# A change to a kernel

A Trainium2 kernel in raw Bass. Each change is traced through the code before it is run; then its result is given, and at the end why.

## The inputs

From the reference program:

~~~python
kernel_name = 'mk_gnn_preln_d4_gnn_r8_c2b613'
~~~

The reference program's inputs, by name, type and shape:

~~~text
x: float32 [1250, 512]
src: int32 [20000]
dst: int32 [20000]
edge_type_2: int32 [20000]
edge_weight: float32 [20000]
node_vec: float32 [1250]
L0_gnn_basis1: float32 [30, 512, 512]
L0_gnn_att1: float32 [2, 30]
L0_gnn_gate_w1: float32 [2, 512, 1]
L0_gnn_root1: float32 [512, 512]
L0_gnn_bias1: float32 [512]
L0_gnn_basis2: float32 [30, 512, 512]
L0_gnn_att2: float32 [2, 30]
L0_gnn_gate_w2: float32 [2, 512, 1]
L0_gnn_root2: float32 [512, 512]
L0_gnn_bias2: float32 [512]
L1_gnn_W0_1: float32 [512, 512]
L1_gnn_W1_1: float32 [512, 512]
L1_gnn_b1: float32 [512]
L1_gnn_W0_2: float32 [512, 512]
L1_gnn_W1_2: float32 [512, 512]
L1_gnn_b2: float32 [512]
L2_gnn_Ws_self: float32 [3, 512, 512]
L2_gnn_Ws_neigh: float32 [3, 512, 512]
L2_gnn_bs: float32 [3, 512]
L3_gnn_W: float32 [4, 512, 128]
L3_gnn_a: float32 [4, 256]
~~~

## The kernel

This version passes the check below. Parts that the changes do not touch are left out, as marked.

~~~python
from contextlib import ExitStack
import numpy as np
import concourse.bass as bass
from concourse import mybir
F32 = mybir.dt.float32
BF16 = mybir.dt.bfloat16
I32 = mybir.dt.int32
ALU = mybir.AluOpType
ACT = mybir.ActivationFunctionType
AX = mybir.AxisListType
NODES, H, EDGES, HEADS, LAT = 1250, 512, 20000, 4, 128
P = 125
NT = NODES // P
KT = H // 128
EC = EDGES // P
BUCKETS = NT * NT
CAP = 256
SLOTS = BUCKETS * CAP
CHUNKS = SLOTS // 128
BASES = 30
LN_EPS = 1e-5
NEG = -3.0e38
SLOPE = 0.2
RGCN0, RGCN1, CONV0, CONV1, SAGE0, SAGE1, SAGE2, GAT = range(8)
LAYERS = [RGCN0, RGCN1, CONV0, CONV1, SAGE0, SAGE1, SAGE2]
def is_rgcn(l):
    return l in (RGCN0, RGCN1)
def is_conv(l):
    return l in (CONV0, CONV1)
def is_sage(l):
    return l in (SAGE0, SAGE1, SAGE2)
def act_groups(l):
    return 3 if is_rgcn(l) else 1
def vec_groups(l):
    return 0 if l == GAT else 1
def build(nc, a, out):
    ctx = ExitStack()
    with ctx:
        def sb(name, shape, dt=F32):
            return ctx.enter_context(nc.sbuf_tensor(name, shape, dt))
        def sem(name):
            return ctx.enter_context(nc.semaphore(name))
        def scratch(name, shape, dt):
            return nc.dram_tensor(name, shape, dt, kind="Internal").ap()
        table_d = scratch("edge_table", [SLOTS, 4], F32)
        weight_d = scratch("adj_weight", [NT, P, NODES], F32)
        count_d = scratch("adj_count", [P, NT, NODES], BF16)
        typed_d = scratch("adj_typed", [P, 2, NT, NODES], BF16)
        count_rest_d = scratch("count_rest", [P, NT, NODES], BF16)
        typed_rest_d = scratch("typed_rest", [P, 2, NT, NODES], BF16)
        total_d = scratch("count_total", [P, NT, NODES], F32)
        x_d = scratch("x_resid", [3, NODES, H], F32)
        hin_d = scratch("conv_in", [NODES, H], F32)
        rows_d = scratch("gat_rows", [2, 8, NODES], F32)
        big = sb("big", [128, 12500 + NT * H])
        adj = big[:, 0:12500].bitcast(BF16).rearrange("p (r k n) -> p r k n", r=2, k=NT)
        selfs = big[:, 12500:].rearrange("p (t f) -> p t f", t=NT)
        running = big[0:P, 0:BUCKETS * EC].rearrange("p (b c) -> p b c", b=BUCKETS)
        zr = sb("zr", [128, 15360])
        parts = zr[:, :].bitcast(BF16).rearrange("p (r s k f) -> p r s k f", r=2, s=3, k=NT)
        zfull = zr[:, 0:NT * H].rearrange("p (k f) -> p k f", k=NT)
        hot = zr[0:P, 0:8000].bitcast(BF16).rearrange("p (b c) -> p b c", b=BUCKETS)
        basis_ring = zr[:, 8000:8000 + 4096].rearrange("p (n k f) -> p n k f", n=4, k=2)
        rk = zr[:, 12096:15360]
        h_all = sb("h_all", [128, NT, H])
        stage_w = h_all[:, 0:5, :].rearrange("p a b -> p (a b)")[:, 0:2500].rearrange("p (n k c) -> p n k c", n=2, k=NT)
        stage_c = h_all[:, 5:8, :].rearrange("p a b -> p (a b)")[:, 0:1250].bitcast(BF16).rearrange("p (n k c) -> p n k c", n=2, k=NT)
        wts = sb("wts", [128, 3, KT, H])
        hT = sb("hT", [128, 2, KT, P])
        bias = sb("bias", [128, 2, H])
        work = sb("work", [128, 8, H])
        zt = work[:, 0:2]
        xin = work[:, 2:4]
        hin = work[:, 4:6]
        ht_tmp = work[:, 6:8]
        onehots = work[:, :, :].rearrange("p a b -> p (a b)").bitcast(BF16)[:, 0:2 * 6 * 128].rearrange("p (n v c) -> p n v c", n=2, v=6)
        edges = sb("edges", [128, 2240])
        rec = edges[0:P, 0:640].rearrange("p (c f) -> p c f", f=4)
        slot = edges[0:P, 640:800].bitcast(I32)
        table = edges[:, 800:1600].rearrange("p (j f) -> p j f", f=4)
        iota4 = edges[:, 0:256].bitcast(BF16).rearrange("p (c j) -> p c j", j=4)
# ... lines 82 to 92 left out
        rest_row = work[:, :, :].rearrange("p a b -> p (a b)")[0:P, 1024:1024 + NODES].bitcast(BF16).rearrange("p (v c) -> p v c", v=2)
        ident = sb("ident", [128, 128])
        hT_flat = hT[:, :, :, :].rearrange("p a k c -> p (a k c)")
        diag = hT_flat[:, 0:512].rearrange("p (n c) -> p n c", n=4)
        tri = hT_flat[:, 512:640]
        ones_f = hT_flat[:, 640:768]
        rest_slab = hT_flat[0:P, 0:625].bitcast(BF16).rearrange("p (k c) -> p k c", k=NT)
        iota_c = sb("iota_c", [128, 128], BF16)
        ones_bf = sb("ones_bf", [128, EC], BF16)
        att = sb("att", [128, 2, 2 * BASES])
        gate_w = sb("gate_w", [128, 2, KT, 2])
        gates = sb("gates", [128, 2, 2])
        score_w = sb("score_w", [128, KT, 8])
        node_scale = sb("node_scale", [128, NT])
        inv_deg = sb("inv_deg", [128, NT])
        stats = sb("stats", [128, 6])
        mv = sb("mv", [128, 4])
        eps = sb("eps", [128, 1])
        fullest = sb("fullest", [128, 1])
        overflow = sb("overflow", [128, 1], I32)
        ps = ctx.enter_context(nc.psum_tensor("ps", [128, 8, 512], F32))
        const_ready = sem("const_ready")
        edge_in = sem("edge_in")
        dve_step = sem("dve_step")
        pool_step = sem("pool_step")
        totals_ready = sem("totals_ready")
        prefix_ready = sem("prefix_ready")
        slots_ready = sem("slots_ready")
        table_clear = sem("table_clear")
        scattered = sem("scattered")
        overflow_ready = sem("overflow_ready")
        raw_ready = sem("raw_ready")
        raw_step = sem("raw_step")
        chunk_hot = sem("chunk_hot")
        chunk_used = sem("chunk_used")
        row_stored = sem("row_stored")
        rest_in = sem("rest_in")
        rest_used = sem("rest_used")
        rest_out = sem("rest_out")
        rest_degree = sem("rest_degree")
        total_in = sem("total_in")
        table_in = sem("table_in")
        att_in = sem("att_in")
        basis_in = [sem(f"basis_in{n}") for n in range(4)]
# ... lines 137 to 198 left out
        work_flat = work[:, :, :].rearrange("p a b -> p (a b)")
        h_flat = h_all[:, :, :].rearrange("p a b -> p (a b)")
        wts_flat = wts[:, :, :, :].rearrange("p r k f -> p (r k f)")
        def pair_hot(m):
            def view(flat, floats):
                return flat[:, floats].bitcast(BF16).rearrange("p (v c j) -> p v c j", c=128, j=4)
            if m % 3 < 2:
                hots = view(work_flat, slice(1536 * (m % 3), 1536 * (m % 3 + 1)))
                return [hots[:, v] for v in range(6)], hots[:, 0:2], hots[:, 2:6]
            nodes = view(h_flat, slice(8 * H, 9 * H))
            coefs = view(work_flat, slice(3072, 4096))
            return [nodes[:, v] for v in range(2)] + [coefs[:, v] for v in range(4)], nodes, coefs
        def slab(n):
            return big[0:P, 5 * NODES + NODES * (n % 4):5 * NODES + NODES * (n % 4 + 1)]
        bucket = rk[0:P, 1600:1760]
        totals = rk[0:P, 1760:1860]
        before = rk[0:P, 1860:1960]
        rank = rk[0:P, 1960:2120]
        high = rk[0:P, 2120:2280]
        first_stats = rk[0:P, 2280:2280 + 6 * NT].rearrange("p (t v) -> p t v", v=6)
        first_mv = rk[0:P, 2340:2340 + 4 * NT].rearrange("p (t v) -> p t v", v=4)
        hh = zr[:, 0:NT * HEADS * (LAT + 1)].rearrange("p (t h f) -> p t h f", t=NT, h=HEADS)
        z0 = NT * HEADS * (LAT + 1)
        ad_rows = zr[:, z0:z0 + 4 * NODES].rearrange("p (h c) -> p h c", h=HEADS)
        neg_t = zr[:, z0 + 4 * NODES:z0 + 6 * NODES].rearrange("p (n c) -> p n c", n=2)
        attn_t = zr[:, z0 + 6 * NODES:z0 + 8 * NODES].rearrange("p (n c) -> p n c", n=2)
        hT_gat = zr[:, 10360:10360 + H * NT * P // 128].rearrange("p (t k c) -> p t k c", t=NT, k=KT)
        type1_in = zr[0:P, 7680:7680 + 5 * NODES].bitcast(BF16).rearrange("p (k n) -> p k n", k=NT)
        pos_t = h_flat[:, 0:3 * NODES].rearrange("p (n c) -> p n c", n=3)
        total_row = h_flat[0:P, 3 * NODES:4 * NODES]
        head_rows = wts_flat[:, 0:4 * NODES].rearrange("p (n v c) -> p n v c", n=2, v=2)
        top_rows = wts_flat[0:2 * NT, 4 * NODES:4 * NODES + 2 * P].rearrange("p (n c) -> p n c", n=2)
        score_rows = wts[0:8, 1].rearrange("p k f -> p (k f)")[:, 0:NODES]
        neg_vec = work_flat[0:P, 8 * H - NODES:8 * H]
        max_t = edges[0:P, 0:NODES].rearrange("p (k c) -> p k c", k=NT)
        a_both = work[:, 0:2, :]
# ... lines 235 to 240 left out
        def hT_tile(g):
            return hT[:, g % 2] if g < NT * GAT else hT_gat[:, g - NT * GAT]
        TOP_ROWS_AT = 3
        def vector_neg(i):
            return i >= (HEADS - 2) * NT and i % 2 == 1
        def top_bank(h):
            return 3 if h in (1, 2) else 7
        block = ctx.enter_context(nc.Block())
        def overflowed(eng):
            eng.wait_ge(overflow_ready, 1)
            return eng.value_load(overflow[0:1, 0:1], min_val=0, max_val=1)
        def rest_tiles_before(l):
            return NT * sum(not is_conv(m) for m in range(l))
        def rest_before(l):
            n = NT * sum(2 if is_rgcn(m) else 1 if is_sage(m) else 0 for m in range(l))
            return n + (NT if l > SAGE0 else 0)
        def rows(ap2d, t):
            return ap2d[t * P:(t + 1) * P, :]
        def z_before(l, kind):
            return NT * sum(kind(m) for m in range(l))
        def agg_before(l):
            return NT * l
        def splits_before(l):
            return NT * sum(2 if is_rgcn(m) else 1 if is_sage(m) else 0 for m in range(l))
        def loads_before(l):
            return sum(4 if is_rgcn(m) or m == GAT else 3 for m in range(l))
        def wait_tiles(eng, n):
            if n <= NT * GAT:
                eng.wait_ge(zvec_mm, n)
            else:
                eng.wait_ge(zact_mm, z_before(GAT, act_groups) + n - NT * GAT)
        FIRST_BASIS2 = 38
        BEFORE_Z = 16
        EARLY = BEFORE_Z + 3 * (NT - 1)
        TABLE_AT = EARLY - 5
        FIRST_STD = 46
        NBAS = 2 * BASES
        @block.sync
        def _(sp):
            sp.dma_start(rk[0:P, 0:160].bitcast(I32), a["src"].rearrange("(p c) -> p c", p=P)).then_inc(edge_in, 16)
            sp.dma_start(rk[0:P, 160:320].bitcast(I32), a["dst"].rearrange("(p c) -> p c", p=P)).then_inc(edge_in, 16)
            sp.dma_start(rk[0:P, 320:480].bitcast(I32), a["edge_type_2"].rearrange("(p c) -> p c", p=P)).then_inc(edge_in, 16)
            sp.dma_start(rk[0:P, 480:640], a["edge_weight"].rearrange("(p c) -> p c", p=P)).then_inc(edge_in, 16)
            def load_basis2(n):
                b, kh = divmod(n, 2)
                buffers = 4 if n < EARLY else 2
                if n >= buffers:
                    sp.wait_ge(basis2_used, n - buffers + 1)
                sp.dma_start(early_ring[:, n % 4] if n < EARLY else basis2_ring[:, n % 2],
                             a["L0_gnn_basis2"][b].rearrange("(k p) f -> p k f", p=128)[:, 2 * kh:2 * kh + 2, :]
                             ).then_inc(basis2_in[n % 4], 16)
            for n in range(NBAS):
                kh, b = divmod(n, BASES)
                if n == 8:
                    sp.dma_start(h_all[0:P], a["x"].rearrange("(t p) f -> p t f", p=P)).then_inc(first_x_in, 16)
                if n >= 4:
                    sp.wait_ge(basis_used, n - 3)
                sp.dma_start(basis_ring[:, n % 4],
                             a["L0_gnn_basis1"][b].rearrange("(k p) f -> p k f", p=128)[:, 2 * kh:2 * kh + 2, :]
                             ).then_inc(basis_in[n % 4], 16)
                if n == FIRST_BASIS2:
                    sp.wait_ge(slots_ready, 1)
                if FIRST_BASIS2 <= n < FIRST_BASIS2 + BEFORE_Z:
                    load_basis2(n - FIRST_BASIS2)
            general = overflowed(sp)
            for n in range(BEFORE_Z, EARLY):
                if n == TABLE_AT:
                    sp.wait_ge(scattered, 16 * EC)
                    with sp.If(general == 0):
                        sp.dma_start(table, table_d.rearrange("(p j) f -> p j f", p=128)).then_inc(table_in, 16)
                load_basis2(n)
            with sp.If(general == 0):
                for qd in range(NT):
                    sp.wait_ge(pair_act, 5 * (qd + 1))
                    sp.dma_start(weight_d[qd], stage_w[0:P, qd % 2].rearrange("p k c -> p (k c)")).then_inc(stage_out[qd % 2], 16)
                    sp.dma_start(count_d[:, qd, :], stage_c[0:P, qd % 2].rearrange("p k c -> p (k c)")).then_inc(stage_out[qd % 2], 16)
                for n in range(2):
                    sp.wait_ge(stage_out[n], 16 * NT)
            with sp.Else():
                for n, name in enumerate(("src", "dst", "edge_type_2")):
                    sp.dma_start(raw_in[:, n * EC:(n + 1) * EC].bitcast(I32), a[name].rearrange("(p c) -> p c", p=P)).then_inc(raw_ready, 16)
                sp.dma_start(raw_in[:, 3 * EC:], a["edge_weight"].rearrange("(p c) -> p c", p=P)).then_inc(raw_ready, 16)
                with sp.Fori(0, NT) as qd:
                    sp.wait_ge(pair_typed, 5 * qd + 6)
                    sp.dma_start(weight_d[bass.ds(qd, 1)].rearrange("o p n -> p (o n)"), stage_w[0:P, 0].rearrange("p k c -> p (k c)")).then_inc(row_stored, 16)
                    sp.dma_start(total_d[:, bass.ds(qd, 1), :].rearrange("p o n -> p (o n)"), stage_w[0:P, 1].rearrange("p k c -> p (k c)")).then_inc(row_stored, 16)
                    sp.dma_start(count_d[:, bass.ds(qd, 1), :].rearrange("p o n -> p (o n)"), stage_c[0:P, 0].rearrange("p k c -> p (k c)")).then_inc(row_stored, 16)
                    sp.dma_start(count_rest_d[:, bass.ds(qd, 1), :].rearrange("p o n -> p (o n)"), stage_c[0:P, 1].rearrange("p k c -> p (k c)")).then_inc(row_stored, 16)
                    for r in range(2):
                        sp.dma_start(typed_rest_d[:, r, bass.ds(qd, 1), :].rearrange("p o n -> p (o n)"), rest_row[:, r, :]).then_inc(row_stored, 16)
                sp.wait_ge(row_stored, 96 * NT)
            def load_rests(l, src):
                wait_tiles(sp, NT * (l + 1))
                rels = 2 if is_rgcn(l) else 1
                for n in range(NT * rels if l != SAGE0 else 2 * NT):
                    t, r = divmod(n % NT if l == SAGE0 else n, rels)
                    if rest_before(l) + n:
                        sp.wait_ge(rest_used, rest_before(l) + n)
                    sp.dma_start(rest_slab, src(r, t)).then_inc(rest_in, 16)
            def typed_rest(r, t):
                return typed_rest_d[:, r, :, t * P:(t + 1) * P]
            def count_rest(r, t):
                return count_rest_d[:, t, :].rearrange("p (k c) -> p k c", k=NT)
# ... lines 344 to 372 left out
            def load_head_rows(h):
                sp.wait_ge(top_row, h + 1)
                sp.dma_start(rows_d[1].rearrange("(v h) (t c) -> h v t c", v=2, t=NT)[h], top_rows[:, h % 2, :]).then_inc(rows_stored, 16)
                sp.wait_ge(rows_stored, 16 * (h + 2))
                if h >= 2:
                    sp.wait_ge(expd, NT * (h - 1))
                for v in range(2):
                    sp.dma_start(head_rows[:, h % 2, v, :], rows_d[1, 4 * v + h].partition_broadcast(128)).then_inc(headrow_in[h % 2], 16)
# ... lines 381 to 396 left out
        def _(pool):
            pool.dma_start(att[:, 0, :], a["L0_gnn_att1"].rearrange("r b -> (r b)").partition_broadcast(128)).then_inc(att_in, 16)
            pool.dma_start(att[:, 1, :], a["L0_gnn_att2"].rearrange("r b -> (r b)").partition_broadcast(128)).then_inc(att_in, 16)
            pool.memset(ident[:, :], 0.0).then_inc(pool_step, 1)
            pool.memset(tri[:, :], 1.0).then_inc(pool_step, 1)
            pool.memset(ones_bf[:, :], 1.0).then_inc(const_ready, 1)
            pool.memset(ones_f, 1.0).then_inc(const_ready, 1)
            pool.memset(eps[:, :], LN_EPS).then_inc(const_ready, 1)
            pool.iota(iota_c[:, :], [[1, 128]], base=0, channel_multiplier=0,
                      allow_small_or_imprecise_dtypes=True).then_inc(const_ready, 1)
            pool.memset(table, -1.0).then_inc(pool_step, 1)
            pool.wait_ge(pool_step, 3)
            pool.affine_select(out=ident[:, :], in_=ident[:, :], compare_op=ALU.not_equal, fill=1.0,
                               base=0, pattern=[[-1, 128]], channel_multiplier=1).then_inc(const_ready, 1)
            pool.affine_select(out=tri[:, :], in_=tri[:, :], compare_op=ALU.is_gt, fill=0.0,
                               base=0, pattern=[[1, 128]], channel_multiplier=-1).then_inc(const_ready, 1)
            pool.dma_start(table_d.rearrange("(p j) f -> p j f", p=128), table).then_inc(table_clear, 16)
            def load_layer(l):
                if is_rgcn(l):
# ... lines 416 to 434 left out
            def load_x(q, src):
                if q >= 2:
                    pool.wait_ge(x_ready, q - 1)
                    pool.wait_ge(x_stored[q % 2], 16 * ((q - 2) // 2 + 1))
                pool.dma_start(xin[0:P, q % 2], src).then_inc(x_in[q % 2], 16)
# ... lines 440 to 442 left out
            pool.wait_ge(table_clear, 16)
            pool.wait_ge(slots_ready, 1)
            for c in range(EC):
                pool.indirect_dma_start(table_d, bass.IndirectOffsetOnAxis(slot[:, c:c + 1], 0), rec[:, c, :], None,
                                        bounds_check=SLOTS - 1, oob_is_err=False).then_inc(scattered, 16)
            for l in LAYERS:
                wait_tiles(pool, NT * (l + 1))
# ... lines 450 to 460 left out
                    def load(t):
                        load_x(NT * blk + t, rows(a["x"] if blk == 0 else x_d[blk - 1], t))
                        if l == CONV1:
                            pool.dma_start(hin[0:P, t % 2], rows(hin_d, t)).then_inc(hin_in[t % 2], 16)
# ... lines 465 to 470 left out
                        if l == RGCN1:
                            pool.wait_ge(h_ready, NT * (l + 1) + t + 1)
                            pool.dma_start(rows(hin_d, t), h_all[0:P, t]).then_inc(hin_stored, 16)
                        if t + 2 < NT:
                            load(t + 2)
                    if l == RGCN1:
                        pool.wait_ge(hin_stored, 16 * NT)
            pool.wait_ge(x_stored[0], 16 * 15)
            pool.wait_ge(x_stored[1], 16 * 15)
            pool.dma_start(selfs[0:P], x_d[2].rearrange("(t p) f -> p t f", p=P)).then_inc(x3_in, 16)
            pool.wait_ge(agg_mm, agg_before(GAT))
            pool.memset(hh[:, :, :, LAT:LAT + 1], 1.0).then_inc(gat_in, 1)
        @block.tensor
        def _(pe):
            pe.wait_ge(const_ready, 6)
            def prefix_product():
                pe.wait_ge(totals_ready, 1)
                pe.matmul(ps[0:P, 4, 0:BUCKETS], lhsT=tri[0:P, 0:P], rhs=totals, start=True, stop=True)
                pe.matmul(ps[:, 4, 128:128 + BUCKETS], lhsT=ones_f[0:P, :], rhs=totals, start=True, stop=True).then_inc(prefix_ready, 1)
            for n in range(NBAS):
                kh, b = divmod(n, BASES)
                if n == BASES:
                    pe.wait_ge(combined_out, 1)
                pe.wait_ge(basis_in[n % 4], 16 * (n // 4 + 1))
                pe.wait_ge(diag_ready, n + 1)
                for r in range(2):
                    for k in range(2):
                        last = pe.matmul(ps[:, 2 * r + k, :], lhsT=diag[:, 2 * (n % 2) + r, :], rhs=basis_ring[:, n % 4, k, :],
                                         start=(b == 0), stop=(b == BASES - 1))
                last.then_inc(basis_used, 1)
                if n == 14:
                    prefix_product()
            def transpose_tile(l, t):
                g = NT * l + t
                pe.wait_ge(h_ready, g + 1)
                if g >= 2:
                    pe.wait_ge(hT_ready, g - 1)
                for k in range(KT):
                    last = pe.transpose(ps[:, g % 2, k * P:(k + 1) * P], h_all[0:P, t, k * 128:(k + 1) * 128], ident[0:P, 0:P])
                last.then_inc(transposed, 1)
            def product(bank, l, t, w):
                g = NT * l + t
                for k in range(KT):
                    last = pe.matmul(bank, lhsT=hT_tile(g)[:, k, :], rhs=w(k), start=(k == 0), stop=(k == KT - 1))
                return last
            def act_bank(q):
                if q >= 2:
                    pe.wait_ge(zact_out, q - 1)
                return ps[0:P, 2 + q % 2, :]
            def vec_bank(q):
                if q >= 2:
                    pe.wait_ge(zvec_out, q - 1)
                return ps[0:P, 4 + q % 2, :]
# ... lines 524 to 617 left out
            with pe.If(general == 0):
                for m in range(BUCKETS // 2):
# ... lines 620 to 630 left out
                    last.then_inc(hot_used, 1)
                pe.wait_ge(pair_act, BUCKETS // 2)
            with pe.Else():
                with pe.Fori(0, NT) as qd:
                    with pe.Fori(0, NT // 2) as qp:
                        pe.wait_ge(pair_typed, 5 * qd + qp + 1)
                        for bb in range(2):
                            def chunk(c, first, last_one):
                                pe.wait_ge(chunk_hot, (10 * qd + 2 * qp + bb) * EC + c + 2)
                                for v, (left, right) in enumerate((((1, 0), (0,)), ((0, 5), (0,)), ((0, 0), (1,)), ((0, 0), (2, 3, 4)))):
                                    for rr in right:
                                        last = pe.matmul(ps[:, bb, v * P:(v + 1) * P], lhsT=onehots[0:P, left[0], left[1], :],
                                                         rhs=onehots[0:P, 0, rr, 0:P], start=first and v == 0,
                                                         stop=last_one, skip_group_check=True)
                                last.then_inc(chunk_used, 1)
# ... lines 646 to 648 left out
                            chunk(EC - 1, False, True)
                pe.wait_ge(pair_typed, BUCKETS // 2 + 1)
            aggregate(RGCN0)
            for l in LAYERS[1:]:
# ... lines 653 to 670 left out
            def transpose_tops(h):
                pe.wait_ge(top_ready, h + 1)
                pe.transpose(ps[0:2 * NT, top_bank(h), 256:256 + P], score2[0:P, h].rearrange("p v t -> p (v t)"),
                             ident[0:P, 0:P]).then_inc(top_transposed, 1)
            pe.wait_ge(zact_out, z_before(GAT + 1, act_groups))
            transpose_tops(0)
            transpose_tops(1)
            pe.wait_ge(gat_in, 1)
            for h in range(HEADS):
                pe.wait_ge(top_row, max(2, h + 1))
                for k in range(NT):
                    if k == TOP_ROWS_AT and 1 <= h < HEADS - 1:
# ... lines 683 to 693 left out
        def _(act):
            act.wait_ge(const_ready, 6)
            act.wait_ge(att_in, 32)
            def copy_half(kh):
                act.wait_ge(basis_used, BASES * (kh + 1))
                for r in range(2):
                    last = act.activation(wts[:, r, 2 * kh:2 * kh + 2, :], ps[:, 2 * r:2 * r + 2, :], ACT.Copy)
                last.then_inc(combined_out, 1)
            def std(q):
                act.wait_ge(var_ready, q + 1)
                act.activation(mv[0:P, 2:3], mv[0:P, 1:2], ACT.Sqrt, bias=eps[0:P, :]).then_inc(std_ready, 1)
            for n in range(NBAS):
# ... lines 706 to 710 left out
                if n == FIRST_STD:
                    act.wait_ge(first_var, 1)
                    act.activation(first_mv[:, :, 2], first_mv[:, :, 1], ACT.Sqrt, bias=eps[0:P, :]).then_inc(first_std, 1)
                for r in range(2):
                    last = act.activation(diag[:, 2 * (n % 2) + r, :], ident[:, :], ACT.Copy,
# ... lines 716 to 718 left out
            def copy_hT(l, t):
                g = NT * l + t
                act.wait_ge(transposed, g + 1)
                if g >= 2 and l != GAT:
                    wait_tiles(act, g - 1)
                act.activation(hT_tile(g).rearrange("p k c -> p (k c)"), ps[:, g % 2, 0:KT * P], ACT.Copy).then_inc(hT_ready, 1)
# ... lines 725 to 753 left out
            wait_tiles(act, NT)
            act.wait_ge(basis2_used, EARLY)
            act.activation(wts[:, 0:2].rearrange("p r k f -> p (r k f)"), early_sum.rearrange("p r k f -> p (r k f)"), ACT.Copy).then_inc(sum_moved, 1)
            def empty_pair(m):
# ... lines 758 to 760 left out
                def blk(v):
                    return ps[0:P, bank:bank + 2, v * P:(v + 1) * P]
                def typed(r):
                    return adj[0:P, r, qd, 2 * qp * P:2 * (qp + 1) * P].rearrange("p (n c) -> p n c", n=2)
                act.activation(typed(0), blk(0), ACT.Copy)
                act.activation(typed(1), blk(1), ACT.Copy, scale=-1.0).then_inc(pair_typed, 1)
                if qp == 0 and qd >= 2:
                    act.wait_ge(stage_out[qd % 2], 32 * (qd // 2))
                act.activation(stage_c[0:P, qd % 2, 2 * qp:2 * qp + 2, :], blk(2), ACT.Copy)
                act.activation(stage_w[0:P, qd % 2, 2 * qp:2 * qp + 2, :], blk(3), ACT.Copy).then_inc(pair_act, 1)
            general = overflowed(act)
            with act.If(general == 0):
# ... lines 773 to 787 left out
            def copy_top_rows(h):
                act.wait_ge(top_transposed, h + 1)
                if h >= 2:
                    act.wait_ge(rows_stored, 16 * h)
                act.activation(top_rows[:, h % 2, :], ps[0:2 * NT, top_bank(h), 256:256 + P], ACT.Copy).then_inc(top_row, 1)
            def below_pos(i):
                h, k = divmod(i, NT)
                if k == 0:
                    act.wait_ge(headrow_in[h % 2], 32 * (h // 2 + 1))
                if i >= 3:
                    act.wait_ge(attn, i - 2)
                if not vector_neg(i):
                    act.activation(neg_t[0:P, i % 2], head_rows[0:P, h % 2, 1, :], ACT.Relu, bias=minus_slope_dst[0:P, k, h:h + 1])
                act.activation(pos_t[0:P, i % 3], head_rows[0:P, h % 2, 0, :], ACT.Relu, bias=minus_dst[0:P, k, h:h + 1]).then_inc(pos_ready, 1)
# ... lines 802 to 813 left out
        def _(dve):
            steps = [0]
            def step(ins):
                steps[0] += 1
                ins.then_inc(dve_step, 1)
                dve.wait_ge(dve_step, steps[0])
            dve.wait_ge(const_ready, 6)
            dve.wait_ge(edge_in, 64)
            sd, quo, low = rk[0:P, 640:960], rk[0:P, 960:1280], rk[0:P, 1280:1600]
            dve.tensor_copy(sd, rk[0:P, 0:320].bitcast(I32))
            step(dve.tensor_scalar(rec[:, :, 2], rk[0:P, 320:480].bitcast(I32), 0, None, ALU.not_equal))
            step(dve.tensor_scalar(quo, sd, float(P), None, ALU.is_ge))
            for k in range(2, NT):
                step(dve.scalar_tensor_tensor(quo, sd, float(k * P), quo, ALU.is_ge, ALU.add))
            step(dve.scalar_tensor_tensor(low, quo, -float(P), sd, ALU.mult, ALU.add))
            dve.tensor_copy(rec[:, :, 0], low[:, 0:EC])
            dve.tensor_copy(rec[:, :, 1], low[:, EC:2 * EC])
            dve.tensor_copy(rec[:, :, 3], rk[0:P, 480:640])
            step(dve.scalar_tensor_tensor(bucket, quo[:, EC:2 * EC], float(NT), quo[:, 0:EC], ALU.mult, ALU.add))
            for b in range(BUCKETS):
                last = dve.tensor_scalar(hot[:, b, :], bucket, float(b), 0.0, ALU.is_equal, ALU.add, accum_out=totals[:, b:b + 1])
            last.then_inc(totals_ready, 1)
            dve.wait_ge(prefix_ready, 1)
            dve.tensor_copy(before, ps[0:P, 4, 0:BUCKETS])
            step(dve.tensor_reduce(fullest[:, :], ps[:, 4, 128:128 + BUCKETS], AX.X, ALU.max))
            dve.tensor_scalar(overflow[:, :], fullest[:, :], CAP + 0.5, None, ALU.is_ge).then_inc(overflow_ready, 1)
            for b in range(BUCKETS):
                last = dve.tensor_tensor_scan(running[:, b, :], ones_bf[0:P, :], hot[:, b, :], before[:, b:b + 1], ALU.mult, ALU.add)
            step(last)
            step(dve.tensor_tensor(running, running, hot, ALU.mult))
            step(dve.tensor_reduce(rank, running.rearrange("p b c -> p c b"), AX.X, ALU.add))
            step(dve.tensor_scalar(high, rank, 128.5, -float(128 * CHUNKS - 1), ALU.is_ge, ALU.mult))
            step(dve.scalar_tensor_tensor(high, bucket, 2.0, high, ALU.mult, ALU.add))
            step(dve.tensor_scalar(rank, rank, -1.0, float(CHUNKS), ALU.add, ALU.mult))
            step(dve.tensor_tensor(rank, rank, high, ALU.add))
            dve.tensor_copy(slot, rank).then_inc(slots_ready, 1)
            def norm_relu(q, xt, ht):
                step(dve.bn_stats(stats[0:P, :], xt))
                dve.bn_aggr(mv[0:P, 0:2], stats[0:P, :]).then_inc(var_ready, 1)
                dve.wait_ge(std_ready, q + 1)
                step(dve.reciprocal(mv[0:P, 3:4], mv[0:P, 2:3]))
                step(dve.tensor_scalar(ht, xt, mv[0:P, 0:1], mv[0:P, 3:4], ALU.subtract, ALU.mult))
                dve.tensor_scalar(ht, ht, 0.0, None, ALU.max).then_inc(h_ready, 1)
            def sum_basis2(n, sums):
                b, kh = divmod(n, 2)
                dve.wait_ge(basis2_in[n % 4], 16 * (n // 4 + 1))
                if n >= 2:
                    dve.wait_ge(basis2_used, n - 1)
                half = early_ring[:, n % 4] if n < EARLY else basis2_ring[:, n % 2]
                for r in range(2):
                    w = sums[:, r, 2 * kh:2 * kh + 2, :]
# ... lines 865 to 885 left out
            for t in range(NT):
                dve.tensor_scalar(h_all[0:P, t], h_all[0:P, t], 0.0, None, ALU.max).then_inc(h_ready, 1)
            summed = [BEFORE_Z]
            for n in range(6, BEFORE_Z):
                sum_basis2(n, early_sum)
            def one_more(l):
                if l == RGCN0 and summed[0] < EARLY:
                    sum_basis2(summed[0], early_sum)
                    summed[0] += 1
            dve.wait_ge(node_in, 16)
            def self_terms_and_splits(l):
                s = splits_before(l)
                dve.wait_ge(weights_in, 16 * loads_before(l + 1))
                for t in range(NT):
# ... lines 900 to 910 left out
                    if is_conv(l):
                        dve.scalar_tensor_tensor(selfs[0:P, t], bank, node_scale[0:P, t:t + 1], bias[0:P, l % 2, :],
                                                 ALU.mult, ALU.add).then_inc(zvec_out, 1)
                    else:
                        dve.tensor_tensor(selfs[0:P, t], bank, bias[0:P, l % 2, :], ALU.add).then_inc(zvec_out, 1)
                    one_more(l)
            def epilogue(l, t):
# ... lines 918 to 927 left out
                if l in (RGCN0, CONV0, SAGE0, SAGE1):
                    dve.tensor_scalar(h_all[0:P, t], tmp, 0.0, None, ALU.max).then_inc(h_ready, 1)
                    return
                q = NT * (RGCN1, CONV1, SAGE2).index(l) + t
# ... lines 932 to 941 left out
            def add_rests(l):
# ... lines 943 to 946 left out
                with dve.If(general != 0):
                    for t in range(NT):
                        dve.wait_ge(rest_used, first + (t + 1) * rels)
                        if is_sage(l):
                            dve.scalar_tensor_tensor(selfs[0:P, t], ps[0:P, 6, :], inv_deg[0:P, t:t + 1], selfs[0:P, t], ALU.mult, ALU.add).then_inc(rest_out, 1)
                        else:
                            dve.tensor_tensor(selfs[0:P, t], ps[0:P, 6, :], selfs[0:P, t], ALU.add).then_inc(rest_out, 1)
                    dve.wait_ge(rest_out, rest_tiles_before(l) + NT)
            self_terms_and_splits(RGCN0)
            def all_edges():
                dve.wait_ge(raw_ready, 64)
                started = [0]
                def first(ins):
                    started[0] += 1
                    ins.then_inc(raw_step, 1)
                    dve.wait_ge(raw_step, started[0])
# ... lines 963 to 978 left out
                with dve.Fori(0, NT) as qd:
                    with dve.Fori(0, NT // 2) as qp:
                        done = [0]
                        def mark(ins):
                            done[0] += 1
                            ins.then_inc(raw_step, 1)
                        def wait_marks():
                            dve.wait_ge(raw_step, started[0] + (5 * qd + qp) * per_pair + done[0])
                        for bb in range(2):
                            dve.wait_ge(chunk_hot, (10 * qd + 2 * qp + bb) * EC + 1)
                            mark(dve.tensor_scalar(rel_node[:, 0, :], raw_node[:, 0, :], tile_base[:, bass.ds(2 * qp + bb, 1)], None, ALU.subtract))
                            mark(dve.tensor_scalar(rel_node[:, 1, :], raw_node[:, 1, :], tile_base[:, bass.ds(qd, 1)], None, ALU.subtract))
                            with dve.Fori(0, EC) as c:
                                wait_marks()
                                dve.wait_ge(chunk_used, (10 * qd + 2 * qp + bb) * EC + c + 1)
                                src, dst = rel_node[:, 0, bass.ds(c, 1)], rel_node[:, 1, bass.ds(c, 1)]
                                dve.tensor_scalar(onehots[0:P, 0, 0, :], iota_c[0:P, :], src, None, ALU.is_equal)
# ... lines 996 to 998 left out
                                dve.tensor_scalar(onehots[0:P, 0, 5, :], iota_c[0:P, :], dst, raw_type[:, 1, bass.ds(c, 1)], ALU.is_equal, ALU.mult)
                                dve.tensor_scalar(onehots[0:P, 1, 0, :], iota_c[0:P, :], dst, raw_type[:, 0, bass.ds(c, 1)], ALU.is_equal, ALU.mult).then_inc(chunk_hot, 1)
                        dve.wait_ge(chunk_used, (10 * qd + 2 * qp + 2) * EC + 1)
                        def blk(v):
                            return ps[0:P, 0:2, v * P:(v + 1) * P]
                        def cols(ap):
                            return ap[:, bass.ds(qp * (2 * P), 2 * P)].rearrange("p (n c) -> p n c", n=2)
# ... lines 1006 to 1019 left out
                        dve.tensor_copy(cols(stage_w[0:P, 0].rearrange("p k c -> p (k c)")), blk(3)).then_inc(pair_typed, 1)
                    dve.wait_ge(row_stored, 96 * qd + 96)
            general = overflowed(dve)
            steps_before = steps[0]
            with dve.If(general == 0):
                dve.wait_ge(table_in, 16)
                dve.tensor_copy(iota4, iota_c[:, :].unsqueeze(2).broadcast_to([128, 128, 4]))
                dve.tensor_copy(node_bf, table[:, :, 0:2].rearrange("p j v -> p v j"))
# ... lines 1028 to 1033 left out
                for m in range(BUCKETS // 2 + 1):
                    if m < BUCKETS // 2:
                        if m >= 3:
                            dve.wait_ge(hot_used, m - 2)
                        dve.tensor_tensor(pair_hot(m)[1], iota4.unsqueeze(1).broadcast_to([128, 2, 128, 4]),
                                          node_bf[:, :, 4 * m:4 * m + 4].unsqueeze(2).broadcast_to([128, 2, 128, 4]), ALU.is_equal).then_inc(nodes_hot, 1)
                    if m >= 1:
                        of, _, coefs = pair_hot(m - 1)
                        dve.wait_ge(nodes_hot, m)
                        dve.tensor_tensor(coefs, of[1].unsqueeze(1).broadcast_to([128, 4, 128, 4]),
                                          coef_bf[:, :, 4 * m - 4:4 * m].unsqueeze(2).broadcast_to([128, 4, 128, 4]), ALU.mult).then_inc(hot_ready, 1)
                for n in range(2):
                    dve.wait_ge(stage_out[n], 16 * NT)
# ... lines 1047 to 1058 left out
            def score_weights(n):
                v, kp = divmod(n, 2)
                if n == 0:
                    dve.wait_ge(weights_in, 16 * loads_before(GAT + 1))
                    dve.wait_ge(a_in, 32)
                prod = hin[:, :, :]
                step(dve.tensor_tensor(prod, wts[:, 0, 2 * kp:2 * kp + 2, :], a_both[:, v:v + 1, :].broadcast_to([128, 2, H]), ALU.mult))
                step(dve.tensor_reduce(score_w[:, 2 * kp:2 * kp + 2, 4 * v:4 * v + 4], prod.rearrange("p k (h f) -> p k h f", h=HEADS), AX.X, ALU.add))
                dve.engine_nop().then_inc(score_w_ready, 1)
            for l in LAYERS[1:]:
# ... lines 1069 to 1071 left out
                if l == SAGE0:
                    dve.wait_ge(deg_mm, 1)
                    step(dve.tensor_copy(inv_deg[0:P, :], ps[0:P, 6, 0:NT]))
                    with dve.If(general != 0):
                        dve.wait_ge(rest_used, rest_before(l) + NT)
                        dve.tensor_tensor(inv_deg[0:P, :], inv_deg[0:P, :], ps[0:P, 7, 0:NT], ALU.add).then_inc(rest_degree, 1)
                        dve.wait_ge(rest_degree, 1)
                    step(dve.tensor_scalar(inv_deg[0:P, :], inv_deg[0:P, :], 1.0, None, ALU.max))
# ... lines 1080 to 1086 left out
                if l == SAGE1:
                    dve.wait_ge(typed_in, 32)
                    dve.tensor_tensor(adj[0:P, 1], adj[0:P, 1], type1_in, ALU.add).then_inc(gat_typed, 1)
            step(dve.tensor_scalar(adj[0:P, 0], adj[0:P, 0], 0.0, NEG, ALU.is_equal, ALU.mult))
            dve.wait_ge(score_mm, NT)
# ... lines 1092 to 1094 left out
            def tile_top(h, t):
                step(dve.tensor_tensor_reduce(max_t, adj[0:P, 0, :, t * P:(t + 1) * P], ad_rows[0:P, h, :].rearrange("p (k c) -> p k c", k=NT),
                                              1.0, NEG, ALU.add, ALU.max, top[0:P, h, t:t + 1]))
            def finish_tops(h):
                src = score[0:P, :, 4 + h]
                step(dve.tensor_tensor(top[0:P, h], top[0:P, h], src, ALU.add))
                step(dve.scalar_tensor_tensor(top[0:P, h], top[0:P, h], SLOPE, top[0:P, h], ALU.mult, ALU.max))
                dve.tensor_tensor(score2[0:P, h, 0], top[0:P, h], src, ALU.subtract)
                dve.scalar_tensor_tensor(score2[0:P, h, 1], src, -SLOPE, top[0:P, h], ALU.mult, ALU.add).then_inc(top_ready, 1)
            dve.wait_ge(adrow_in, 16 * HEADS)
            for h in range(2):
# ... lines 1106 to 1108 left out
            def finish_head(h):
                dve.wait_ge(attn_used, NT * (h + 1))
                b0 = 4 * (h % 2)
                den = ps[0:P, b0:b0 + 3, 0:3 * (LAT + 1)].rearrange("p n (c f) -> p n c f", c=3)[:, :, :, LAT]
                step(dve.tensor_scalar(rden[0:P, 0:9].rearrange("p (n c) -> p n c", n=3), den, 1e-30, None, ALU.max))
                step(dve.tensor_scalar(rden[0:P, 9:10], ps[0:P, b0 + 3, LAT:LAT + 1], 1e-30, None, ALU.max))
                step(dve.reciprocal(rden[0:P], rden[0:P]))
                for t in range(NT):
                    c0 = (t % 3) * (LAT + 1)
                    x = selfs[0:P, t, h * LAT:(h + 1) * LAT]
                    last = dve.scalar_tensor_tensor(x, ps[0:P, b0 + t // 3, c0:c0 + LAT], rden[0:P, t:t + 1], x, ALU.mult, ALU.add)
                last.then_inc(head_out, 1)
            dve.wait_ge(gat_typed, 1)
            dve.wait_ge(x3_in, 16)
            def smaller(i):
                h, k = divmod(i, NT)
                if vector_neg(i):
                    dve.tensor_scalar(neg_vec, head_rows[0:P, h % 2, 1, :], minus_slope_dst[0:P, k, h:h + 1], 0.0,
                                      ALU.add, ALU.max).then_inc(neg_ready, 1)
                    dve.wait_ge(neg_ready, sum(vector_neg(j) for j in range(i + 1)))
                dve.wait_ge(pos_ready, i + 1)
                neg = neg_vec if vector_neg(i) else neg_t[0:P, i % 2]
                dve.tensor_tensor(pos_t[0:P, i % 3], pos_t[0:P, i % 3], neg, ALU.min).then_inc(below, 1)
            def attention(count, ready):
                smaller(0)
                for i in range(HEADS * NT):
# ... lines 1135 to 1139 left out
                    ready(i)
                    dve.tensor_tensor(attn_t[0:P, i % 2], pos_t[0:P, i % 3], count(i), ALU.mult).then_inc(attn, 1)
                    if i % NT == 1 and i > NT:
                        finish_head(i // NT - 1)
# ... lines 1144 to 1154 left out
_INS = ["x", "src", "dst", "edge_type_2", "edge_weight", "node_vec",
# ... lines 1156 to 1159 left out
def kernel(**inputs):
# ... lines 1161 to 1164 left out
    for name in _INS:
        arr = np.ascontiguousarray(inputs[name])
        arrays[f"in_{name}"] = arr
        args[name] = nc.dram_tensor(f"in_{name}", arr.shape, mybir.dt.from_np(arr.dtype), kind="ExternalInput").ap()
    out = nc.dram_tensor("out_x", (NODES, H), F32, kind="ExternalOutput").ap()
# ... lines 1170 to 1173 left out
~~~

## The check

Each version is built for the chip and then run in the instruction-level simulator with its race detector on. The run must end, and the outputs must be finite and agree with the reference within bounds. A version can fail by a data race, a semaphore race, a deadlock, NaN or inf, wrong values, a read of memory that it has not written, or a refusal by the build. The simulator fills memory that was never written with NaN and refuses most reads of bytes that still belong to an earlier tile.

## Change 1, to the kernel above

~~~diff
--- before.py
+++ after.py
@@ -55,11 +55,13 @@
         big = sb("big", [128, 12500 + NT * H])
         adj = big[:, 0:12500].bitcast(BF16).rearrange("p (r k n) -> p r k n", r=2, k=NT)
         selfs = big[:, 12500:].rearrange("p (t f) -> p t f", t=NT)
-        running = big[0:P, 0:BUCKETS * EC].rearrange("p (b c) -> p b c", b=BUCKETS)
         zr = sb("zr", [128, 15360])
         parts = zr[:, :].bitcast(BF16).rearrange("p (r s k f) -> p r s k f", r=2, s=3, k=NT)
         zfull = zr[:, 0:NT * H].rearrange("p (k f) -> p k f", k=NT)
-        hot = zr[0:P, 0:8000].bitcast(BF16).rearrange("p (b c) -> p b c", b=BUCKETS)
+        tile_hot = zr[0:P, 0:NT * EC].rearrange("p (k c) -> p k c", k=NT)
+        same_dst = zr[0:P, 1600:1600 + NT * EC].rearrange("p (k c) -> p k c", k=NT)
+        running = zr[0:P, 3200:3200 + NT * EC].rearrange("p (k c) -> p k c", k=NT)
+        chosen = zr[0:P, 4800:4800 + NT * EC].rearrange("p (k c) -> p k c", k=NT)
         basis_ring = zr[:, 8000:8000 + 4096].rearrange("p (n k f) -> p n k f", n=4, k=2)
         rk = zr[:, 12096:15360]
         h_all = sb("h_all", [128, NT, H])
@@ -108,15 +110,18 @@
         stats = sb("stats", [128, 6])
         mv = sb("mv", [128, 4])
         eps = sb("eps", [128, 1])
-        fullest = sb("fullest", [128, 1])
         overflow = sb("overflow", [128, 1], I32)
         ps = ctx.enter_context(nc.psum_tensor("ps", [128, 8, 512], F32))
         const_ready = sem("const_ready")
         edge_in = sem("edge_in")
         dve_step = sem("dve_step")
         pool_step = sem("pool_step")
-        totals_ready = sem("totals_ready")
-        prefix_ready = sem("prefix_ready")
+        firsts_ready = sem("firsts_ready")
+        firsts_spread = sem("firsts_spread")
+        tails_ready = sem("tails_ready")
+        carry_ready = sem("carry_ready")
+        faults_ready = sem("faults_ready")
+        faults_summed = sem("faults_summed")
         slots_ready = sem("slots_ready")
         table_clear = sem("table_clear")
         scattered = sem("scattered")
@@ -211,12 +216,18 @@
         def slab(n):
             return big[0:P, 5 * NODES + NODES * (n % 4):5 * NODES + NODES * (n % 4 + 1)]
         bucket = rk[0:P, 1600:1760]
-        totals = rk[0:P, 1760:1860]
-        before = rk[0:P, 1860:1960]
-        rank = rk[0:P, 1960:2120]
-        high = rk[0:P, 2120:2280]
-        first_stats = rk[0:P, 2280:2280 + 6 * NT].rearrange("p (t v) -> p t v", v=6)
-        first_mv = rk[0:P, 2340:2340 + 4 * NT].rearrange("p (t v) -> p t v", v=4)
+        first_diag = rk[0:P, 1760:1760 + P]
+        same_tile = rk[0:P, 1888:1888 + P]
+        later_tile = zr[0:P, 6400:6400 + P]
+        drops = zr[0:P, 6528:6528 + EC]
+        tails = zr[0:P, 6688:6688 + NT]
+        starts = zr[0:P, 6698:6698 + NT]
+        faults = zr[0:P, 6708:6708 + 4]
+        skipped = zr[:, 6712:6713]
+        rank = rk[0:P, 2016:2176]
+        high = rk[0:P, 2176:2336]
+        first_stats = rk[0:P, 2336:2336 + 6 * NT].rearrange("p (t v) -> p t v", v=6)
+        first_mv = rk[0:P, 2396:2396 + 4 * NT].rearrange("p (t v) -> p t v", v=4)
         hh = zr[:, 0:NT * HEADS * (LAT + 1)].rearrange("p (t h f) -> p t h f", t=NT, h=HEADS)
         z0 = NT * HEADS * (LAT + 1)
         ad_rows = zr[:, z0:z0 + 4 * NODES].rearrange("p (h c) -> p h c", h=HEADS)
@@ -269,12 +280,11 @@
                 eng.wait_ge(zvec_mm, n)
             else:
                 eng.wait_ge(zact_mm, z_before(GAT, act_groups) + n - NT * GAT)
-        FIRST_BASIS2 = 38
-        BEFORE_Z = 16
-        EARLY = BEFORE_Z + 3 * (NT - 1)
-        TABLE_AT = EARLY - 5
-        FIRST_STD = 46
+        FIRST_BASIS2 = 12
+        BEFORE_Z = 46
         NBAS = 2 * BASES
+        EARLY = NBAS
+        FIRST_STD = 18
         @block.sync
         def _(sp):
             sp.dma_start(rk[0:P, 0:160].bitcast(I32), a["src"].rearrange("(p c) -> p c", p=P)).then_inc(edge_in, 16)
@@ -298,18 +308,14 @@
                 sp.dma_start(basis_ring[:, n % 4],
                              a["L0_gnn_basis1"][b].rearrange("(k p) f -> p k f", p=128)[:, 2 * kh:2 * kh + 2, :]
                              ).then_inc(basis_in[n % 4], 16)
-                if n == FIRST_BASIS2:
-                    sp.wait_ge(slots_ready, 1)
                 if FIRST_BASIS2 <= n < FIRST_BASIS2 + BEFORE_Z:
                     load_basis2(n - FIRST_BASIS2)
             general = overflowed(sp)
             for n in range(BEFORE_Z, EARLY):
-                if n == TABLE_AT:
-                    sp.wait_ge(scattered, 16 * EC)
-                    with sp.If(general == 0):
-                        sp.dma_start(table, table_d.rearrange("(p j) f -> p j f", p=128)).then_inc(table_in, 16)
                 load_basis2(n)
+            sp.wait_ge(scattered, 16 * EC)
             with sp.If(general == 0):
+                sp.dma_start(table, table_d.rearrange("(p j) f -> p j f", p=128)).then_inc(table_in, 16)
                 for qd in range(NT):
                     sp.wait_ge(pair_act, 5 * (qd + 1))
                     sp.dma_start(weight_d[qd], stage_w[0:P, qd % 2].rearrange("p k c -> p (k c)")).then_inc(stage_out[qd % 2], 16)
@@ -483,10 +489,15 @@
         @block.tensor
         def _(pe):
             pe.wait_ge(const_ready, 6)
-            def prefix_product():
-                pe.wait_ge(totals_ready, 1)
-                pe.matmul(ps[0:P, 4, 0:BUCKETS], lhsT=tri[0:P, 0:P], rhs=totals, start=True, stop=True)
-                pe.matmul(ps[:, 4, 128:128 + BUCKETS], lhsT=ones_f[0:P, :], rhs=totals, start=True, stop=True).then_inc(prefix_ready, 1)
+            def spread_firsts():
+                pe.wait_ge(firsts_ready, 1)
+                pe.matmul(ps[0:P, 4, 0:P], lhsT=ones_f[0:P, 0:P], rhs=first_diag, start=True, stop=True).then_inc(firsts_spread, 1)
+            def carry_ranks():
+                pe.wait_ge(tails_ready, 1)
+                pe.matmul(ps[0:P, 5, 0:NT], lhsT=same_tile, rhs=tails, start=True, stop=True).then_inc(carry_ready, 1)
+            def sum_faults():
+                pe.wait_ge(faults_ready, 1)
+                pe.matmul(ps[:, 4, 256:260], lhsT=ones_f[0:P, :], rhs=faults, start=True, stop=True).then_inc(faults_summed, 1)
             for n in range(NBAS):
                 kh, b = divmod(n, BASES)
                 if n == BASES:
@@ -498,8 +509,12 @@
                         last = pe.matmul(ps[:, 2 * r + k, :], lhsT=diag[:, 2 * (n % 2) + r, :], rhs=basis_ring[:, n % 4, k, :],
                                          start=(b == 0), stop=(b == BASES - 1))
                 last.then_inc(basis_used, 1)
-                if n == 14:
-                    prefix_product()
+                if n == 1:
+                    spread_firsts()
+                if n == 4:
+                    carry_ranks()
+                if n == 7:
+                    sum_faults()
             def transpose_tile(l, t):
                 g = NT * l + t
                 pe.wait_ge(h_ready, g + 1)
@@ -829,24 +844,42 @@
             dve.tensor_copy(rec[:, :, 0], low[:, 0:EC])
             dve.tensor_copy(rec[:, :, 1], low[:, EC:2 * EC])
             dve.tensor_copy(rec[:, :, 3], rk[0:P, 480:640])
-            step(dve.scalar_tensor_tensor(bucket, quo[:, EC:2 * EC], float(NT), quo[:, 0:EC], ALU.mult, ALU.add))
-            for b in range(BUCKETS):
-                last = dve.tensor_scalar(hot[:, b, :], bucket, float(b), 0.0, ALU.is_equal, ALU.add, accum_out=totals[:, b:b + 1])
-            last.then_inc(totals_ready, 1)
-            dve.wait_ge(prefix_ready, 1)
-            dve.tensor_copy(before, ps[0:P, 4, 0:BUCKETS])
-            step(dve.tensor_reduce(fullest[:, :], ps[:, 4, 128:128 + BUCKETS], AX.X, ALU.max))
-            dve.tensor_scalar(overflow[:, :], fullest[:, :], CAP + 0.5, None, ALU.is_ge).then_inc(overflow_ready, 1)
-            for b in range(BUCKETS):
-                last = dve.tensor_tensor_scan(running[:, b, :], ones_bf[0:P, :], hot[:, b, :], before[:, b:b + 1], ALU.mult, ALU.add)
-            step(last)
-            step(dve.tensor_tensor(running, running, hot, ALU.mult))
-            step(dve.tensor_reduce(rank, running.rearrange("p b c -> p c b"), AX.X, ALU.add))
+            qs, qd = quo[:, 0:EC], quo[:, EC:2 * EC]
+            dve.tensor_scalar(first_diag, ident[0:P, 0:P], qd[:, 0:1], None, ALU.mult).then_inc(firsts_ready, 1)
+            dve.scalar_tensor_tensor(bucket, qd, float(NT), qs, ALU.mult, ALU.add)
+            dve.memset(same_dst[:, :, 0:1], 0.0)
+            dve.tensor_tensor(same_dst[:, :, 1:EC], qd[:, 1:EC].unsqueeze(1).broadcast_to([P, NT, EC - 1]),
+                              qd[:, 0:EC - 1].unsqueeze(1).broadcast_to([P, NT, EC - 1]), ALU.is_equal)
+            step(dve.tensor_tensor(tile_hot, qs.unsqueeze(1).broadcast_to([P, NT, EC]),
+                                   iota_c[0:P, 0:NT].unsqueeze(2).broadcast_to([P, NT, EC]), ALU.is_equal))
+            hot_row, same_row, running_row = (v.rearrange("p k c -> p (k c)") for v in (tile_hot, same_dst, running))
+            step(dve.tensor_tensor_scan(running_row, same_row, hot_row, 0.0, ALU.mult, ALU.add))
+            dve.tensor_copy(tails, running[:, :, EC - 1])
+            dve.tensor_copy(starts, tile_hot[:, :, 0])
+            dve.wait_ge(firsts_spread, 1)
+            dve.scalar_tensor_tensor(same_tile, ps[0:P, 4, 0:P], qd[:, EC - 1:EC], tri[0:P, 0:P], ALU.is_equal, ALU.mult).then_inc(tails_ready, 1)
+            step(dve.scalar_tensor_tensor(later_tile, ps[0:P, 4, 0:P], qd[:, EC - 1:EC], tri[0:P, 0:P], ALU.is_lt, ALU.mult))
+            dve.tensor_reduce(faults[:, 0:1], later_tile, AX.X, ALU.max)
+            step(dve.tensor_tensor(drops[:, 0:EC - 1], qd[:, 1:EC], qd[:, 0:EC - 1], ALU.is_lt))
+            dve.tensor_reduce(faults[:, 1:2], drops[:, 0:EC - 1], AX.X, ALU.max)
+            dve.memset(faults[:, 3:4], 0.0)
+            dve.wait_ge(carry_ready, 1)
+            step(dve.tensor_tensor(tile_hot[:, :, 0], ps[0:P, 5, 0:NT], starts, ALU.add))
+            step(dve.tensor_tensor_scan(running_row, same_row, hot_row, 0.0, ALU.mult, ALU.add))
+            step(dve.tensor_copy(tile_hot[:, :, 0], starts))
+            step(dve.tensor_tensor(chosen, running, tile_hot, ALU.mult))
+            step(dve.tensor_reduce(rank, chosen.rearrange("p k c -> p c k"), AX.X, ALU.add))
+            step(dve.tensor_scalar(drops, rank, CAP + 0.5, None, ALU.is_ge))
+            dve.tensor_reduce(faults[:, 2:3], drops, AX.X, ALU.max).then_inc(faults_ready, 1)
             step(dve.tensor_scalar(high, rank, 128.5, -float(128 * CHUNKS - 1), ALU.is_ge, ALU.mult))
             step(dve.scalar_tensor_tensor(high, bucket, 2.0, high, ALU.mult, ALU.add))
             step(dve.tensor_scalar(rank, rank, -1.0, float(CHUNKS), ALU.add, ALU.mult))
-            step(dve.tensor_tensor(rank, rank, high, ALU.add))
-            dve.tensor_copy(slot, rank).then_inc(slots_ready, 1)
+            dve.tensor_tensor(rank, rank, high, ALU.add)
+            dve.wait_ge(faults_summed, 1)
+            step(dve.tensor_reduce(skipped, ps[:, 4, 256:260], AX.X, ALU.add))
+            dve.tensor_scalar(overflow[:, :], skipped, 0.5, None, ALU.is_ge).then_inc(overflow_ready, 1)
+            step(dve.tensor_scalar(skipped, skipped, float(SLOTS), None, ALU.mult))
+            dve.tensor_scalar(slot, rank, skipped[0:P], None, ALU.add).then_inc(slots_ready, 1)
             def norm_relu(q, xt, ht):
                 step(dve.bn_stats(stats[0:P, :], xt))
                 dve.bn_aggr(mv[0:P, 0:2], stats[0:P, :]).then_inc(var_ready, 1)
~~~

### Trace

1. The diff, hunk by hunk.
 - Views: `running` leaves `big`; `hot` goes; `tile_hot`, `same_dst`, `running`, `chosen` take `zr` columns 0:6400.
 - Semaphores: `totals_ready`, `prefix_ready` and the tensor `fullest` go; six semaphores are added.
 - `rk`/`zr` scratch: `first_diag`, `same_tile`, `later_tile`, `drops`, `tails`, `starts`, `faults`, `skipped`; `rank`, `high`, `first_stats`, `first_mv` move.
 - Constants: `FIRST_BASIS2` 38→12, `BEFORE_Z` 16→46, `EARLY` 43→60, `FIRST_STD` 46→18.
 - Sync: the `slots_ready` wait is removed; the table load moves after all early loads.
 - PE: three small products after n = 1, 4, 7, in banks 4, 5, 4.
 - DVE: the slot computation is rewritten.

2. Layout. In `zr`: 0:1600, 1600:3200, 3200:4800, 4800:6400, then `later_tile` 6400:6525, `drops` 6528:6688, `tails` to 6698, `starts` to 6708, `faults` to 6712, `skipped` 6712. `basis_ring` starts at 8000. In `rk`: `bucket` ends at 1760, `first_diag` 1885, `same_tile` 1888:2013, `rank` 2016:2176, `high` to 2336, `first_stats` to 2396, `first_mv` to 2436 of 3264. No printed overlap. SBUF use does not grow, and `fullest` goes.

3. Does the DVE read anything before it has landed? The Trainium skill says program order alone does not make a same-engine read-after-write safe. `step` waits on the instruction's own increment, and strict FIFO puts earlier DVE instructions before it. `same_dst` (memset and compare) is covered by the step on `tile_hot`; the first scan is stepped before `tails` is copied. `later_tile` and `drops` are stepped before their reductions. The unstepped `dve.tensor_tensor(rank, rank, high, ALU.add)` is followed by a stepped reduction before `slot` reads `rank`. `skipped` is stepped before each read. Closed.

4. Cross-engine reads. `first_diag` is written with `firsts_ready`; PE waits for it. `ones_f`, `tri`, `ident`, `iota_c` are under `const_ready` 6 (ones_bf, ones_f, eps, iota_c, ident, tri: six increments). `tails` precedes the `same_tile` instruction that carries `tails_ready`. All four `faults` columns are written before `faults_ready`: 0 and 1 by reductions, 3 by memset, 2 by the signalling reduction.

5. Banks. `spread_firsts` writes bank 4 columns 0:125; DVE reads after `firsts_spread`. `sum_faults` writes bank 4 columns 256:260 after `faults_ready`, which follows both DVE reads of 0:125. Could `carry_ranks` collide with the `later_tile` read? It writes bank 5 while that read is of bank 4. Each product is start and stop, so clearing bits loses no sum. The basis sums stay in banks 0 to 3. The vector product reuses bank 4 only after `h_ready`, behind the `skipped` reduction on the DVE. Closed.

6. Arithmetic. The spread matmul gives out[p,m] = first tile of partition m. `tri[p,m]` is 1 where m > p, so `same_tile[p,m]` says that p's last destination tile equals m's first. The carry for m sums the tails of earlier matching partitions. In sorted order, any partition between them lies wholly in that tile and its tail counts it all, so the sum is right.
 The scan is `same*state + hot`; `same_dst` is 0 at column 0, so the flattened 1600-element row resets at each source tile. Injecting the carry in `tile_hot[:, :, 0]` raises only the first run. `starts` is then restored and `chosen` picks the edge's own tile. Rank is 1-based, as the unchanged formula `(rank - 1)*CHUNKS` requires: rank 1, bucket 0 gives 0; rank 129 gives 25600 - 25599 = 1.

7. What if the destinations are not sorted by tile? A drop inside a partition sets column 1; a drop between partitions sets column 0 through `is_lt`; rank above 256 sets column 2. The ones product sums them, `overflow` becomes 1 and the general path runs. `slot` then gets at least 25600 added, outside `bounds_check=SLOTS - 1` with `oob_is_err=False`. The maximum fault sum is 375, and 375*25600 = 9.6 million plus a rank term of at most about 4 million stays below 2^24. Sorted input leaves `skipped` 0. Both paths get a defined flag.

8. Operand legality. `scalar_tensor_tensor` on `same_tile` has one PSUM tensor, an SBUF [P,1] scalar and an SBUF tensor. SBUF inputs start at partition 0, so they share a quadrant. Broadcast views are [P,10,160], with the bf16 `iota_c` values 0 to 9 exact. PSUM outputs come from PE in fp32. Nothing to refuse appears.

9. Deadlock between PE and DVE: at n = 1 PE waits `firsts_ready`, which needs only edges and constants. DVE waits `firsts_spread` (after n = 1), then `carry_ready` (after n = 4, needing `tails_ready`, signalled before that wait), then `faults_summed` (after n = 7, signalled before). Each wait's producer lies earlier in the other stream. Closed.

10. Deadlock in the basis schedule. Load 0 is issued at n = 12; load 5 at n = 17, needing `basis2_used` 2. The DVE prints `range(6, BEFORE_Z)` after the first normalisation, so sums 0 to 5 lie in left-out lines. ACT waits `first_var` at n = 18. If six sums precede `first_var`, Sync needs only `basis_used` 14 at n = 17, which diagonals 0 to 17 permit. If they follow it, Sync at n = 16 pauses on `basis2_used` 1 after having issued basis 16, and diagonals up to 18 need no basis beyond that. Middle: n = 36 loads 24, needing 21 used; DVE works through 6 to 45 without PE. Last: n = 57 loads 45. Loads 46 to 59 need used 43 to 56, supplied by sums to 45 and then `one_more`. The earlier version fitted 27 such sums there; 14 are needed now. Closed as far as printed.

11. Was the removed `slots_ready` wait protecting memory? `running` used to fill `big` 0:16000, and it has moved. The declarations of `early_ring` are left out. They cannot be guessed, but the ring was already in use during the RGCN0 self terms, when `parts`, spanning all of `zr`, is produced, which argues against an overlap with the new scratch. `slab` views in `big` start at 6250, and adjacency writes come after `sum_moved`. No conflict is printed.

12. `EARLY = NBAS` leaves any later basis2 loop empty. ACT then copies the complete `early_sum` to `wts[:, 0:2]` after `basis2_used` 60, signalling `sum_moved`. Who waits on `sum_moved` is left out. A reader that waited only on `basis2_used` 60 would now be unordered with that copy; no such line is printed.

13. Table load. Sync waits `scattered` 16*160, then loads `table`; DVE waits `table_in` after the RGCN0 self terms, and Sync needs from DVE `basis2_used` 56, which those terms supply. `iota4` overwrites `rec` only after `table_in`, hence after the scatter. In the Else branch the scatter wait still precedes the raw loads. Closed.

14. Weighing: no printed fault. The riskiest new access is the early ring load without `slots_ready`, closed by `running` now being a view of `zr`; the residual doubt is the unseen consumer of `sum_moved`. The forecast is that the version passes.

Verdict before the run: it passes the check (chance of passing: 80 in 100).

### Result

The version passed the check. It also gave the right result on a Trainium2 chip.

## Why change 1 passed

A near version failed with a data race:

~~~text
RaceCondition: Single-core race (core 0)
WRITE(zr) without proper synchronization with prior op READ(zr) which is DVE instruction #36, but this WRITE is only synchronized with DVE instructions through #35.
Prior Instruction I-11766 : DVE TensorReduce wait:S[dve_step]>=21 out=[dt.float32@zr_set+6710:[[15360, 125], [1, 1]]] in=[dt.float32@zr_set+14272:[[15360, 125], [1, 160]]] op=AluOpType.max axis=AxisListType.X  update:S[faults_ready]++1
[cut]
~~~

From that version to this one:

~~~diff
--- before.py
+++ after.py
@@ -870,6 +870,6 @@
             step(dve.tensor_tensor(chosen, running, tile_hot, ALU.mult))
             step(dve.tensor_reduce(rank, chosen.rearrange("p k c -> p c k"), AX.X, ALU.add))
-            step(dve.tensor_scalar(high, rank, CAP + 0.5, None, ALU.is_ge))
-            dve.tensor_reduce(faults[:, 2:3], high, AX.X, ALU.max).then_inc(faults_ready, 1)
+            step(dve.tensor_scalar(drops, rank, CAP + 0.5, None, ALU.is_ge))
+            dve.tensor_reduce(faults[:, 2:3], drops, AX.X, ALU.max).then_inc(faults_ready, 1)
             step(dve.tensor_scalar(high, rank, 128.5, -float(128 * CHUNKS - 1), ALU.is_ge, ALU.mult))
             step(dve.scalar_tensor_tensor(high, bucket, 2.0, high, ALU.mult, ALU.add))
~~~

The easiest place to break was the `CAP` test beside the slot arithmetic. `dve.tensor_reduce(faults[:, 2:3], drops, AX.X, ALU.max).then_inc(faults_ready, 1)` is not stepped, and the next DVE instruction writes `high`. Here the reduction reads `drops`, `zr` columns 6528:6688, and `high` is columns 14272:14432, so the two share no bytes.

In the near version the reduction read `high`. The message shows it: input column 14272 is 12096 + 2176, the start of `high`; output column 6710 is `faults[:, 2:3]`. It waited for `dve_step` 21 but signalled only `faults_ready`. The following `step(dve.tensor_scalar(high, rank, 128.5, ...))` waited for nothing further, so it is likely the cut write, covered through #35 and not #36.

The rule, from the message about this pair: the DVE write over bytes that an earlier DVE instruction reads needed that read's completion; queue order did not satisfy the checker. The Trainium skill warns of same-engine read-after-write and does not settle this reverse case.

A limit remains: the passing version has `overflow` reading `skipped`, then a write of `skipped`, with no printed wait between. The checker accepted that pair; no run shows why.

The trace in hindsight. The forecast was right. Step 3 decided the DVE ordering, but asked only about reads before data lands; it never tested writes over bytes still being read, so the near version's fault and the `overflow`/`skipped` pair went unexamined.

Step 7, "Sorted input leaves `skipped` 0": false as stated; sorted input with a rank above 256 sets column 2 and makes it nonzero. Its 375 is an upper bound, not the maximum: the last partition has no later one, so its column 0 is always 0. The bound below 2^24 still holds.

Step 8, "Broadcast views are [P,10,160]": not all of them; the `same_dst` compare uses [P,10,159] views, which changes nothing in its conclusion.

Step 10 relied on left-out ACT and `sum_basis2` lines. Step 11 inferred where `early_ring` lies, and step 12 left the reader of `sum_moved` open. The pass settles these doubts for the tested run only; it does not exercise every path.

To carry over. When vector scratch is reused in a rewritten chain, check each unstepped read against the next write of the same bytes, as well as each write against its later reads. An increment on another semaphore protects nothing unless the writer waits for it, or for something that another engine signals after waiting for it.
